# Final accumulation moved from the DRAM scratch `total` onto the output tensor, with bounds-checked indirect adds

A Trainium2 kernel in raw Bass, reviewed for correctness before it was run.

## The reference

~~~python
import numpy as np
import jax
import jax.numpy as jnp
def _softmax(x, axis=-1):
    return jax.nn.softmax(x, axis=axis)
def _gelu(x):
    return jax.nn.gelu(x, approximate=True)
def _silu(x):
    return jax.nn.silu(x)
def _sigmoid(x):
    return jax.nn.sigmoid(x)
def _layernorm(x, axis=-1, eps=1e-05):
    m = jnp.mean(x, axis=axis, keepdims=True)
    v = jnp.var(x, axis=axis, keepdims=True)
    return (x - m) / jnp.sqrt(v + eps)
def _scatter_add(tgt, idx, src, axis=0):
    return tgt.at[idx].add(src)
def _segment_sum(src, seg, n):
    return jax.ops.segment_sum(src, seg, n)
kernel_name = 'mk_gps_d1_gnn_r8_f39080'
def setup_inputs(seed: int=0):
    np.random.seed(seed)
    _w = jnp.asarray
    def _rec_inputs():
        import jax
        import jax.numpy as jnp
        _gk = jax.random.key(seed)
        x = -0.0003713 + 1 * jax.random.normal(jax.random.fold_in(_gk, 1), (6250, 256), jnp.float32)
        src = jax.random.randint(jax.random.fold_in(_gk, 2), (200000,), 0, 6250, jnp.int32)
        dst = jnp.minimum((6250 * jax.random.uniform(jax.random.fold_in(_gk, 3), (200000,)) ** 2.0).astype(jnp.int32), 49999)
        _o = jnp.argsort(dst, stable=True)
        src = src[_o]
        dst = dst[_o]
        edge_weight = jax.random.uniform(jax.random.fold_in(_gk, 12), (200000,), jnp.float32, 0.0, 0.999999)
        return (x, src, dst, edge_weight)
    x, src, dst, edge_weight = _rec_inputs()
    def _L0_gnn_setup():
        import jax, jax.numpy as jnp
        import numpy as np
        N_NODES = 6250
        N_EDGES = 100000
        D = 256
        key = jax.random.key(seed)
        k1, k2, k3, k4, k5, k6 = jax.random.split(key, 6)
        x = jax.random.normal(k1, (N_NODES, D), dtype=jnp.float32)
        edge_row = jax.random.randint(k2, (N_EDGES,), 0, N_NODES, dtype=jnp.int32)
        edge_col = jax.random.randint(k3, (N_EDGES,), 0, N_NODES, dtype=jnp.int32)
        edge_val = jax.random.uniform(k4, (N_EDGES,), dtype=jnp.float32)
        stdv = 1.0 / np.sqrt(D)
        weight = jax.random.uniform(k5, (D, D), minval=-stdv, maxval=stdv, dtype=jnp.float32)
        bias = jax.random.uniform(k6, (D,), minval=-stdv, maxval=stdv, dtype=jnp.float32)
        return {'x': x, 'edge_row': edge_row, 'edge_col': edge_col, 'edge_val': edge_val, 'weight': weight, 'bias': bias}
    _L0_gnn_all = _L0_gnn_setup()
    _L0_gnn_in = {k: v for k, v in _L0_gnn_all.items() if k in ('weight', 'bias')}
    del _L0_gnn_all
    def _L0_mix_setup():
        import jax, jax.numpy as jnp
        import numpy as np
        D_MODEL = 256
        NHEAD = 8
        D_HEAD = D_MODEL // NHEAD
        DIM_FF = 1024
        B, L = (4, 2048)
        LN_EPS = 1e-05
        def _layernorm(x, g, b):
            mu = jnp.mean(x, axis=-1, keepdims=True)
            var = jnp.mean((x - mu) ** 2, axis=-1, keepdims=True)
            return (x - mu) * jax.lax.rsqrt(var + LN_EPS) * g + b
        def _phi(x):
            return jnp.where(x > 0, x + 1.0, jnp.exp(x))
        key = jax.random.key(seed)
        ks = jax.random.split(key, 16)
        s_in = 1.0 / np.sqrt(D_MODEL)
        s_ff = 1.0 / np.sqrt(DIM_FF)
        inp = {'x': jax.random.normal(ks[0], (B, L, D_MODEL), dtype=jnp.float32), 'Wq': jax.random.normal(ks[1], (D_MODEL, D_MODEL), dtype=jnp.float32) * s_in, 'bq': jnp.zeros((D_MODEL,), jnp.float32), 'Wk': jax.random.normal(ks[2], (D_MODEL, D_MODEL), dtype=jnp.float32) * s_in, 'bk': jnp.zeros((D_MODEL,), jnp.float32), 'Wv': jax.random.normal(ks[3], (D_MODEL, D_MODEL), dtype=jnp.float32) * s_in, 'bv': jnp.zeros((D_MODEL,), jnp.float32), 'Wo': jax.random.normal(ks[4], (D_MODEL, D_MODEL), dtype=jnp.float32) * s_in, 'bo': jnp.zeros((D_MODEL,), jnp.float32), 'W1': jax.random.normal(ks[5], (D_MODEL, DIM_FF), dtype=jnp.float32) * s_in, 'b1': jnp.zeros((DIM_FF,), jnp.float32), 'W2': jax.random.normal(ks[6], (DIM_FF, D_MODEL), dtype=jnp.float32) * s_ff, 'b2': jnp.zeros((D_MODEL,), jnp.float32), 'ln1_g': jnp.ones((D_MODEL,), jnp.float32), 'ln1_b': jnp.zeros((D_MODEL,), jnp.float32), 'ln2_g': jnp.ones((D_MODEL,), jnp.float32), 'ln2_b': jnp.zeros((D_MODEL,), jnp.float32)}
        return inp
    _L0_mix_all = _L0_mix_setup()
    _L0_mix_in = {k: v for k, v in _L0_mix_all.items() if k in ('Wq', 'bq', 'Wk', 'bk', 'Wv', 'bv', 'Wo', 'bo', 'W1', 'b1', 'W2', 'b2', 'ln1_g', 'ln1_b', 'ln2_g', 'ln2_b')}
    del _L0_mix_all
    def _L0_ffn_setup():
        import jax, jax.numpy as jnp
        import numpy as np
        E = 8
        K = 2
        D = 256
        H = 512
        DOUT = 256
        EPS = 1e-05
        key = jax.random.key(seed)
        ks = jax.random.split(key, 9)
        s = 0.02
        return {'x': jax.random.normal(ks[0], (4, 1024, D), jnp.float32), 'gamma': 1.0 + 0.05 * jax.random.normal(ks[1], (D,), jnp.float32), 'beta': 0.05 * jax.random.normal(ks[2], (D,), jnp.float32), 'Wr': 0.01 * jax.random.normal(ks[3], (D, E), jnp.float32), 'br': jnp.zeros((E,), jnp.float32), 'W1': s * jax.random.normal(ks[4], (E, D, H), jnp.float32), 'b1': s * jax.random.normal(ks[5], (E, H), jnp.float32), 'W2': s * jax.random.normal(ks[6], (E, H, DOUT), jnp.float32), 'b2': s * jax.random.normal(ks[7], (E, DOUT), jnp.float32)}
    _L0_ffn_all = _L0_ffn_setup()
    _L0_ffn_in = {k: v for k, v in _L0_ffn_all.items() if k in ('gamma', 'beta', 'Wr', 'br', 'W1', 'b1', 'W2', 'b2')}
    del _L0_ffn_all
    return {'x': x, 'src': src, 'dst': dst, 'edge_weight': edge_weight, 'L0_gnn_weight': _L0_gnn_in['weight'], 'L0_gnn_bias': _L0_gnn_in['bias'], 'L0_mix_Wq': _L0_mix_in['Wq'], 'L0_mix_bq': _L0_mix_in['bq'], 'L0_mix_Wk': _L0_mix_in['Wk'], 'L0_mix_bk': _L0_mix_in['bk'], 'L0_mix_Wv': _L0_mix_in['Wv'], 'L0_mix_bv': _L0_mix_in['bv'], 'L0_mix_Wo': _L0_mix_in['Wo'], 'L0_mix_bo': _L0_mix_in['bo'], 'L0_mix_W1': _L0_mix_in['W1'], 'L0_mix_b1': _L0_mix_in['b1'], 'L0_mix_W2': _L0_mix_in['W2'], 'L0_mix_b2': _L0_mix_in['b2'], 'L0_mix_ln1_g': _L0_mix_in['ln1_g'], 'L0_mix_ln1_b': _L0_mix_in['ln1_b'], 'L0_mix_ln2_g': _L0_mix_in['ln2_g'], 'L0_mix_ln2_b': _L0_mix_in['ln2_b'], 'L0_ffn_gamma': _L0_ffn_in['gamma'], 'L0_ffn_beta': _L0_ffn_in['beta'], 'L0_ffn_Wr': _L0_ffn_in['Wr'], 'L0_ffn_br': _L0_ffn_in['br'], 'L0_ffn_W1': _L0_ffn_in['W1'], 'L0_ffn_b1': _L0_ffn_in['b1'], 'L0_ffn_W2': _L0_ffn_in['W2'], 'L0_ffn_b2': _L0_ffn_in['b2']}
def reference(x, src, dst, edge_weight, L0_gnn_weight, L0_gnn_bias, L0_mix_Wq, L0_mix_bq, L0_mix_Wk, L0_mix_bk, L0_mix_Wv, L0_mix_bv, L0_mix_Wo, L0_mix_bo, L0_mix_W1, L0_mix_b1, L0_mix_W2, L0_mix_b2, L0_mix_ln1_g, L0_mix_ln1_b, L0_mix_ln2_g, L0_mix_ln2_b, L0_ffn_gamma, L0_ffn_beta, L0_ffn_Wr, L0_ffn_br, L0_ffn_W1, L0_ffn_b1, L0_ffn_W2, L0_ffn_b2):
    import jax
    import jax.numpy as jnp
    def _L0_gnn_ref(x, edge_row, edge_col, edge_val, weight, bias):
        import jax, jax.numpy as jnp
        import numpy as np
        N_NODES = 6250
        N_EDGES = 100000
        D = 256
        support = x @ weight
        msgs = edge_val[:, None] * support[edge_col]
        agg = jax.ops.segment_sum(msgs, edge_row, num_segments=N_NODES)
        return jax.nn.relu(agg + bias + x)
    def _L0_mix_ref(x, Wq, bq, Wk, bk, Wv, bv, Wo, bo, W1, b1, W2, b2, ln1_g, ln1_b, ln2_g, ln2_b):
        import jax, jax.numpy as jnp
        import numpy as np
        D_MODEL = 256
        NHEAD = 8
        D_HEAD = D_MODEL // NHEAD
        DIM_FF = 1024
        B, L = (4, 2048)
        LN_EPS = 1e-05
        def _layernorm(x, g, b):
            mu = jnp.mean(x, axis=-1, keepdims=True)
            var = jnp.mean((x - mu) ** 2, axis=-1, keepdims=True)
            return (x - mu) * jax.lax.rsqrt(var + LN_EPS) * g + b
        def _phi(x):
            return jnp.where(x > 0, x + 1.0, jnp.exp(x))
        Bq, Lq, _ = x.shape
        q = (x @ Wq + bq).reshape(Bq, Lq, NHEAD, D_HEAD)
        k = (x @ Wk + bk).reshape(Bq, Lq, NHEAD, D_HEAD)
        v = (x @ Wv + bv).reshape(Bq, Lq, NHEAD, D_HEAD)
        q_phi = _phi(q)
        k_phi = _phi(k)
        kv = jnp.einsum('blhd,blhe->bhde', k_phi, v)
        k_sum = k_phi.sum(axis=1)
        z = 1.0 / (jnp.einsum('blhd,bhd->blh', q_phi, k_sum) + 1e-06)
        out = jnp.einsum('blhd,bhde,blh->blhe', q_phi, kv, z)
        out = out.reshape(Bq, Lq, D_MODEL) @ Wo + bo
        x = _layernorm(x + out, ln1_g, ln1_b)
        ff = jax.nn.relu(x @ W1 + b1) @ W2 + b2
        x = _layernorm(x + ff, ln2_g, ln2_b)
        return x
    def _L0_ffn_ref(x, gamma, beta, Wr, br, W1, b1, W2, b2):
        import jax, jax.numpy as jnp
        import numpy as np
        E = 8
        K = 2
        D = 256
        H = 512
        DOUT = 256
        EPS = 1e-05
        mu = jnp.mean(x, axis=-1, keepdims=True)
        var = jnp.mean(jnp.square(x - mu), axis=-1, keepdims=True)
        xn = (x - mu) * jax.lax.rsqrt(var + EPS) * gamma + beta
        logits = jnp.einsum('bsd,de->bse', xn, Wr) + br
        top_vals, top_idx = jax.lax.top_k(logits, K)
        w = jax.nn.softmax(top_vals, axis=-1)
        w_full = jnp.einsum('bsk,bske->bse', w, jax.nn.one_hot(top_idx, E, dtype=w.dtype))
        y = jnp.zeros(x.shape[:-1] + (DOUT,), x.dtype)
        for e in range(E):
            h = jax.nn.gelu(jnp.einsum('bsd,dh->bsh', xn, W1[e]) + b1[e], approximate=False)
            y_e = jnp.einsum('bsh,hd->bsd', h, W2[e]) + b2[e]
            y = y + y_e * w_full[..., e, None]
        return y
    xn = _layernorm(x, axis=-1)
    x = x + _L0_gnn_ref(xn, src, dst, edge_weight, L0_gnn_weight, L0_gnn_bias) + _L0_mix_ref(xn[None], L0_mix_Wq, L0_mix_bq, L0_mix_Wk, L0_mix_bk, L0_mix_Wv, L0_mix_bv, L0_mix_Wo, L0_mix_bo, L0_mix_W1, L0_mix_b1, L0_mix_W2, L0_mix_b2, L0_mix_ln1_g, L0_mix_ln1_b, L0_mix_ln2_g, L0_mix_ln2_b)[0]
    x = x + _L0_ffn_ref(_layernorm(x, axis=-1)[None], L0_ffn_gamma, L0_ffn_beta, L0_ffn_Wr, L0_ffn_br, L0_ffn_W1, L0_ffn_b1, L0_ffn_W2, L0_ffn_b2)[0]
    return x
_drawn_inputs = setup_inputs
def setup_inputs(seed=0):
    import zlib
    import numpy as np
    out = dict(_drawn_inputs(seed))
    spreads = {'L0_mix_bq': (0.0, 2.0),
     'L0_mix_bk': (0.0, 2.0),
     'L0_mix_bv': (0.0, 0.1),
     'L0_mix_bo': (0.0, 0.1),
     'L0_mix_b1': (0.0, 0.376),
     'L0_mix_b2': (0.0, 0.274),
     'L0_mix_ln1_g': (1.0, 0.2),
     'L0_mix_ln1_b': (0.0, 0.1),
     'L0_mix_ln2_g': (1.0, 0.2),
     'L0_mix_ln2_b': (0.0, 0.1),
     'L0_ffn_br': (0.0, 0.409)}
    factors = {'L0_gnn_bias': 6.044,
     'L0_mix_Wq': 8.0,
     'L0_mix_Wk': 8.0,
     'L0_mix_Wv': 8.0,
     'L0_ffn_gamma': 8.0,
     'L0_ffn_beta': 8.0,
     'L0_ffn_Wr': 4.198,
     'L0_ffn_W1': 2.955,
     'L0_ffn_b1': 22.764,
     'L0_ffn_W2': 2.87,
     'L0_ffn_b2': 21.729}
    for name, (base, spread) in spreads.items():
        noise = np.random.default_rng([zlib.crc32(name.encode()), seed]).standard_normal(out[name].shape)
        drawn = base * np.exp(spread * noise) if base else spread * noise
        out[name] = jnp.asarray(drawn.astype(out[name].dtype))
    for name, factor in factors.items():
        out[name] = (out[name] * factor).astype(out[name].dtype)
    return out
~~~

## The kernel before

This version passed the check below.

Parts that the change does not touch are left out, as marked.

~~~python
import concourse.bass as bass
from concourse import mybir
from contextlib import ExitStack
F32 = mybir.dt.float32
BF16 = mybir.dt.bfloat16
F16 = mybir.dt.float16
F32R = mybir.dt.float32r
I32 = mybir.dt.int32
I16 = mybir.dt.int16
U32 = mybir.dt.uint32
ALU = mybir.AluOpType
ACT = mybir.ActivationFunctionType
AX = mybir.AxisListType.X
ds = bass.ds
P = 128
N = 6250
NE = 200000
D = 256
KC = D // P
NH = 8
DH = D // NH
FF = 1024
FC = FF // P
E = 8
H = 512
HC = H // P
EPS = 1e-5
NB = -(-N // P)
LASTN = N - (NB - 1) * P
GB = 4
FULL = NB // GB
assert NB == FULL * GB + 1
EDGE_COLS = NE // P
TAILE = NE - P * EDGE_COLS
JT = 7
CH = 8
STREAMS = 2
BATCH = JT * CH
NQ = -(-(EDGE_COLS + 1) // BATCH)
ECP = NQ * BATCH
PAIRS = NQ // 2
assert NQ == 2 * PAIRS and PAIRS == FULL + 2
NOWHERE = 60 * P
KEPT = 14
RUN = 16
KP = 104
NF = 4
RECW = NF
MARK = 0x20002000
LOW_BITS = 0x1FFF9FFF
assert (JT * P + NB * (RUN - 1)) // RUN <= KP
DUP = JT
MROWS = NB + DUP
assert MROWS == 56
ROOM = STREAMS * (RUN - 1)
HALF = 8
UNITS = HALF // 2
NG = (NE + NB * (ROOM + P - 1)) // P
STEPS_G = -(-NG // HALF)
NG = STEPS_G * HALF
ROWS = 4
HOTS = 3
AHEAD_HOT = HOTS - 1
AHEAD_LOW = AHEAD_HOT + 1
WIN = 8
NWIN = -(-STEPS_G // WIN)
NPART = 4
WT = WIN * HALF
NSLOT = NG * P
assert NG % NPART == 0 and NG // NPART <= 512
ZERO_DMAS = 14
assert NSLOT * RECW % (P * ZERO_DMAS) == 0
ZW0 = NSLOT * RECW // (P * ZERO_DMAS)
DUMP = 2048
assert KP * RUN <= DUMP
KV_LAST = (NB - 1) * 5 // 6
BEGIN = KV_LAST + 2
EVERY = 12
LOADED = BEGIN + FULL * EVERY + 12
# ... lines 80 to 86 left out
TOPK = 2
PT = 2 * P
CAP = NB * P + PT
NPAIR = (TOPK * NB * P + E * (PT - 1)) // PT
ZW = D + E + 4
TOK = D + E
RING = 5
AHEAD = RING - 1
STEP = 4
LEAD = 4
STEPS = FULL + 2 - LEAD
LAST = STEPS * STEP
ZB = 3
assert TOPK * GB * P == STEP * PT
assert TOPK * GB * P * (STEPS + LEAD - 2) - E * (PT - 1) > PT * (LAST - 1)
assert LAST < NPAIR <= P
def wait(eng, sem, value, passed=None):
# ... lines 104 to 107 left out
class Chain:
    def __init__(self, eng, sem, passed=None):
        self.eng, self.sem, self.base, self.off, self.k, self.passed = eng, sem, 0, 0, 0, passed
    def __call__(self, ins, apart=False):
        self.k += 1
        ins.then_inc(self.sem, 1)
        (wait_apart if apart else wait)(self.eng, self.sem, self.off + (self.base + self.k), self.passed)
    def turn(self, i, per):
        self.base, self.off, self.k = self.base + self.k, i * per, 0
# ... lines 117 to 124 left out
        if chain is not None:
            chain.off, chain.k = i * per - first * per, 0
        body(i)
        if chain is not None:
            chain.end_turn(per)
    if chain is not None:
        chain.after(last - first, per)
def over_sort(eng, chain, per, body):
    half = KEPT // 2
    body(0, GB, GB, 2)
    over_turns(eng, chain, 1, half - 1, per, lambda i: body(i, GB, GB, 2))
    body(half - 1, GB, GB, 1)
    over_turns(eng, chain, half, FULL - 1, per, lambda i: body(i, GB, GB, 0))
    body(FULL - 1, GB, 1, 0)
    body(FULL, 1, 0, 0)
    body(FULL + 1, 0, 0, 0)
SORT_SEQ = 36
def program(nc, x, src, dst, edge_weight, gnn_w, gnn_b, Wq, bq, Wk, bk, Wv, bv, Wo, bo,
            W1, b1, W2, b2, ln1_g, ln1_b, ln2_g, ln2_b, gamma, beta, Wr, br, eW1, eb1, eW2, eb2, out):
    support = nc.dram_tensor("support", (NB * P, D), F32).ap()
    slots = nc.dram_tensor("slots", (NSLOT + STREAMS * DUMP, RECW), BF16).ap()
    xnb = nc.dram_tensor("xnb", (NB * P, D), F32).ap()
    resid = nc.dram_tensor("resid", (NB * P, D), F32).ap()
    routed = nc.dram_tensor("routed", (E * CAP + PT, ZW), F32).ap()
    total = nc.dram_tensor("total", (NB * P + PT, D), F32).ap()
    ctx = ExitStack()
    with ctx:
        def sem(name):
            return ctx.enter_context(nc.semaphore(name))
        def alloc(stack, name, shape, dt=F32):
            return stack.enter_context(nc.sbuf_tensor(name, shape, dt))
        ident = alloc(ctx, "ident", [P, P])
        iota_row = alloc(ctx, "iota_row", [P, P])
        ones = alloc(ctx, "ones", [P, P])
        eps_col = alloc(ctx, "eps_col", [P, 1])
        b1_cols = alloc(ctx, "b1_cols", [P, E, HC])
        ps = [ctx.enter_context(nc.psum_tensor(f"ps{i}", [P, 512], F32)) for i in range(8)]
        early = ExitStack()
        wg_sb = alloc(early, "wg_sb", [P, KC, D])
        wkv_sb = alloc(early, "wkv_sb", [P, KC, 2 * D])
        wq_sb = alloc(early, "wq_sb", [P, KC, D])
        wo_sb = alloc(early, "wo_sb", [P, KC, D])
        w1_sb = alloc(early, "w1_sb", [P, KC, FF])
        w2_sb = alloc(early, "w2_sb", [P, FC, D])
        bkv_b = alloc(early, "bkv_b", [P, 2 * D])
        row_b = alloc(early, "row_b", [P, 7, D])
        bq_col = alloc(early, "bq_col", [P, KC])
        b1_col = alloc(early, "b1_col", [P, FC])
        blockones = alloc(early, "blockones", [P, P])
# ... lines 174 to 209 left out
        rec = [alloc(sorting, f"rec{k}", [P, CH, RUN, RECW], BF16) for k in range(2)]
        st_pos = [alloc(sorting, f"st_pos{k}", [P, CH], I32) for k in range(2)]
        tot = alloc(sorting, "tot", [P, STREAMS, NB])
        gcount = alloc(sorting, "gcount", [P, NB])
        gint = alloc(sorting, "gint", [P, NB], I32)
        gbase = alloc(sorting, "gbase", [P, NB])
        runs = alloc(sorting, "runs", [P, CH + STREAMS, NB + 1])
        nrun = alloc(sorting, "nrun", [P, CH, NB + 1], I32)
        first = alloc(sorting, "first", [P, CH, NB + 1])
        shift = alloc(sorting, "shift", [P, CH, NB + 1])
        reach = alloc(sorting, "reach", [P, CH, NB + 1])
        top_shift = alloc(sorting, "top_shift", [P, CH])
        rank = alloc(sorting, "rank", [P, NB, CH], F16)
        pos_i = alloc(sorting, "pos_i", [P, BATCH], I32)
        low_i = alloc(sorting, "low_i", [P, BATCH], I32)
        low_b = alloc(sorting, "low_b", [P, BATCH], BF16)
        high_b = alloc(sorting, "high_b", [P, BATCH], BF16)
# ... lines 227 to 233 left out
        sorting.close()
        dest_i = alloc(early, "dest_i", [P, NG], I32)
        raws = [alloc(early, f"raws{a}", [P, WT, RECW], BF16) for a in range(2)]
        t_bits = alloc(early, "t_bits", [P, 3, WT], I32)
        t_dst = [alloc(early, f"t_dst{a}", [P, WT], I32) for a in range(2)]
        t_low = [alloc(early, f"t_low{a}", [P, WT], BF16) for a in range(2)]
        t_w = [alloc(early, f"t_w{a}", [P, WT]) for a in range(2)]
# ... lines 241 to 263 left out
        R = alloc(early, "R", [P, NB + 1, D])
# ... lines 265 to 270 left out
        tri_l = alloc(late, "tri_l", [P, P])
        tok_all = alloc(late, "tok_all", [P, NB], I32)
        part_col = alloc(late, "part_col", [P, 1])
        first_row = alloc(late, "first_row", [P, E])
        empty = alloc(late, "empty", [P, 2, ZW])
        zx = [alloc(late, f"zx{r}", [P, GB, ZW]) for r in range(ZB)]
        zT = alloc(late, "zT", [P, KC, GB * P])
# ... lines 278 to 291 left out
        posf = alloc(late, "posf", [P, TOPK, GB])
        pos_r = [alloc(late, f"pos_r{r}", [P, TOPK, GB], I32) for r in range(ZB)]
        tail_f = alloc(late, "tail_f", [P, E])
        tail_i = alloc(late, "tail_i", [P, E], I32)
        filled_i = alloc(late, "filled_i", [P, E], I32)
        taken = alloc(late, "taken", [P, E])
        ends = alloc(late, "ends", [P, E])
# ... lines 299 to 303 left out
        step_row = alloc(late, "step_row", [P, NPAIR - LAST])
        expert_i = alloc(late, "expert_i", [P, NPAIR], I32)
        row_i = alloc(late, "row_i", [P, NPAIR], I32)
        b1_sel = [alloc(late, f"b1_sel{q}", [P, HC]) for q in range(2)]
        y_w = [alloc(late, f"y_w{q}", [P, 2, D]) for q in range(2)]
        zt = [alloc(late, f"zt{r}", [P, 2, ZW]) for r in range(RING)]
        zt_t = [alloc(late, f"zt_t{q}", [P, KC, PT]) for q in range(2)]
        h_t = [alloc(late, f"h_t{q}", [P, HC, PT]) for q in range(2)]
        w1_sel = [alloc(late, f"w1_sel{q}", [P, KC * H]) for q in range(2)]
        b2_b = alloc(late, "b2_b", [P, E, D])
# ... lines 314 to 407 left out
        ztc_done = sem("ztc_done")
        logit_done = sem("logit_done")
        gap_done = sem("gap_done")
        exp_done = sem("exp_done")
        mask_done = sem("mask_done")
        rank_done = sem("rank_done")
        place_done = sem("place_done")
        const_l = sem("const_l")
        bias_in = sem("bias_in")
        cols_in = sem("cols_in")
        weights_in = sem("weights_in")
        picked = sem("picked")
        ztt_done = sem("ztt_done")
        w1_done = sem("w1_done")
        empty_in = sem("empty_in")
        tail_done = sem("tail_done")
        tail_sent = sem("tail_sent")
        map_done = sem("map_done")
        tz_done = sem("tz_done")
        up_done = sem("up_done")
        gelu_done = sem("gelu_done")
        down_done = sem("down_done")
        y_done = sem("y_done")
        y_added = sem("y_added")
        out_stored = sem("out_stored")
        scattered = [sem(f"scattered{k}") for k in range(2)]
        raw_in = [sem(f"raw_in{k}") for k in range(2)]
        gathered = [[sem(f"gathered{h}{q}") for q in range(UNITS)] for h in range(ROWS)]
        xb_in = [sem(f"xb_in{k}") for k in range(2)]
        y_in = [sem(f"y_in{k}") for k in range(3)]
        v_stored = [sem(f"v_stored{k}") for k in range(3)]
        z_sent = [sem(f"z_sent{k}") for k in range(ZB)]
        zt_in = [sem(f"zt_in{k}") for k in range(RING)]
        MIXW_DMAS = 18
        LATE_DMAS = 4
        SCAT_ALL = NQ * CH // STREAMS * 16
        STORES = 16 * (FULL + 1)
        EARLY = (3, 4, 6, 7)
        LATER = (5, 0, 1, 2)
        def flagged(q, k, kept):
            if kept:
                return flags[:, ds(q, 1), :].rearrange("p a (j b c) -> p (a j) b c", b=NB, c=CH)
            return onehot[k][:, :, :, :]
        def blocks(g):
            return GB if g < FULL else 1
        def stores_before(g, k):
            return 16 * len(range(k, g + 1, 3))
        def sends_before(g, k):
            return sum(16 * TOPK * blocks(n) for n in range(k, g + 1, ZB))
        def needed(k):
            return k + LEAD - 2 if k < STEPS else FULL
        block = ctx.enter_context(nc.Block())
        @block.sync
        def _(sp):
            split = P * EDGE_COLS
            sp.wait_ge(e_ready, 1)
            for buf, a in ((eb[:, :].bitcast(I32), src), (ea[:, :].bitcast(I32), dst), (ec[:, :], edge_weight)):
                sp.dma_start(buf[:, 0:EDGE_COLS], a[0:split].rearrange("(p j) -> p j", p=P)).then_inc(edges_in, 16)
                with nc.allow_non_contiguous_dma(reason="the edges left over, one a partition"):
                    sp.dma_start(buf[0:TAILE, EDGE_COLS:EDGE_COLS + 1], a[split:NE].rearrange("(p j) -> p j", j=1)).then_inc(edges_in, 16)
            def load_x(to, g, nb, done):
                if nb == GB:
                    sp.dma_start(to[:, :, :], x[ds(g * (GB * P), GB * P), :].rearrange("(t p) d -> p t d", p=P)).then_inc(done, 16)
                else:
                    sp.dma_start(to[0:LASTN, 0, :], x[FULL * GB * P:N, :]).then_inc(done, 16)
            load_x(xin, 0, GB, x_in)
            for w, a in ((wg_sb[:, :, :], gnn_w), (wkv_sb[:, :, 0:D], Wk), (wkv_sb[:, :, D:2 * D], Wv),
# ... lines 475 to 509 left out
            def load_rows(to, a, g, done):
                row = g * (GB * P)
                sp.dma_start(to[:, 0:blocks(g), :], a[row:row + blocks(g) * P, :].rearrange("(t p) d -> p t d", p=P)).then_inc(done, 16)
            def load_expert(e):
                for n, (w, chunks) in enumerate(((eW1, KC), (eW2, HC))):
# ... lines 515 to 530 left out
            def store_resid(g):
                row = g * (GB * P)
                sp.wait_ge(mix_done, g + 1)
                sp.dma_start(resid[row:row + blocks(g) * P, :].rearrange("(t p) d -> p t d", p=P),
                             fin[:, 0:blocks(g), :]).then_inc(resid_stored, 16)
            for s in range(STEPS_G + 2):
# ... lines 537 to 539 left out
                        sp.wait_ge(kxn_done, g)
                        load_x(xa, g, blocks(g), xa_in)
                    if b % GB == 0 and g == FULL + 1:
                        sp.wait_ge(kxn_done, g)
                        load_x(xa, 0, GB, xa_in)
                if s % WIN == 2 and s // WIN + 2 < NWIN:
                    load_slots(s // WIN + 2)
                for g in range(FULL + 1):
                    if local(g, s) == -1:
                        row = g * (GB * P)
                        sp.wait_ge(xnb_ready, g + 1)
                        sp.dma_start(xnb[row:row + blocks(g) * P, :].rearrange("(t p) d -> p t d", p=P),
                                     xb2[:, 0:blocks(g), :]).then_inc(xnb_stored, 16)
                        if g < FULL:
                            load_x(xa, g + 1, blocks(g + 1), xa_in)
                    if local(g, s) == 18 and g < FULL:
                        store_resid(g)
                        load_x(xf, g + 1, blocks(g + 1), xf_in)
                if s == LOADED + 1:
                    first_tail_loads()
            store_resid(FULL)
            def store_v(g):
                row = g * (GB * P)
                sp.wait_ge(v_done, g + 1)
                sp.dma_start(total[row:row + blocks(g) * P, :].rearrange("(t p) d -> p t d", p=P),
                             y[g % 3][:, 0:blocks(g), :]).then_inc(v_stored[g % 3], 16)
            def load_xb(g):
                if g <= FULL:
                    load_rows(xb[g % 2], xnb, g, xb_in[g % 2])
            def load_y(g):
                if g <= FULL:
                    sp.wait_ge(z_done, g - 2)
                    sp.wait_ge(v_stored[g % 3], stores_before(g - 3, g % 3))
                    load_rows(y[g % 3], resid, g, y_in[g % 3])
            store_v(0)
            load_xb(2)
            sp.wait_ge(resid_stored, STORES)
            sp.wait_ge(carried, NG)
            for e in LATER:
                load_expert(e)
            sp.dma_start(b2_b[:, :, :].rearrange("p e n -> p (e n)"), eb2.rearrange("e n -> (e n)").partition_broadcast(P)).then_inc(bias_in, 16)
            for g in range(1, LEAD):
                store_v(g)
                load_xb(g + 2)
                load_y(g + 2)
            def load_pair(i):
                if i % STEP == 0 and i <= LAST:
                    sp.wait_ge(map_done, i // STEP + 1)
                    for k in range(ZB):
                        sp.wait_ge(z_sent[k], sends_before(needed(i // STEP), k))
                    if i == LAST:
                        sp.wait_ge(empty_in, 32)
                        sp.wait_ge(tail_sent, 16 * E)
                if i >= RING:
                    sp.wait_ge(y_added, 32 * (i - RING + 1))
                row = sp.value_load(row_i[0:1, i:i + 1], min_val=0, max_val=E * CAP)
                sp.dma_start(zt[i % RING][:, :, :], routed[ds(row, PT), :].rearrange("(t p) c -> p t c", p=P)).then_inc(zt_in[i % RING], 16)
            for i in range(AHEAD):
                load_pair(i)
            for i in range(NPAIR):
                k, j = i // STEP, i % STEP
                if i + AHEAD < NPAIR:
                    load_pair(i + AHEAD)
                if i == 1:
                    store_v(LEAD)
                    load_xb(LEAD + 2)
                    load_y(LEAD + 2)
                if k + LEAD < FULL and j == 2:
                    store_v(k + LEAD + 1)
                    load_xb(k + LEAD + 3)
                    load_y(k + LEAD + 3)
            sp.wait_ge(y_added, 32 * NPAIR)
            sp.dma_start(out, total[0:N, :]).then_inc(out_stored, 16)
            sp.wait_ge(out_stored, 16)
        @block.gpsimd
        def _(pool):
            seq = Chain(pool, pool_seq)
            pool.memset(zeros[:, :], 0.0).then_inc(z_ready, 1)
            pool.memset(ones_bf[:, :], 1.0)
            seq(pool.memset(ones[:, :], 1.0))
            seq(pool.memset(blank[:, :, :], 0.0))
            pool.iota(blank[:, :, :].rearrange("p t c -> p (t c)").bitcast(I16).rearrange("p (t c) -> p t c", c=RECW)[:, :, RECW - 1],
                      [[1, ZW0 // RECW]], base=0, channel_multiplier=0).then_inc(z_ready, 1)
            pool.affine_select(out=tri_bf[:, :], in_=ones_bf[:, :], compare_op=ALU.is_gt, fill=0.0, base=0,
                               pattern=[[1, P]], channel_multiplier=-1)
            pool.iota(iota_row[:, :], [[1, P]], base=0, channel_multiplier=0, allow_small_or_imprecise_dtypes=True)
            pool.iota(k16[:, 1:2], [[0, 1]], base=0, channel_multiplier=RUN, allow_small_or_imprecise_dtypes=True)
            pool.iota(k16[:, 0:1], [[0, 1]], base=0, channel_multiplier=1, allow_small_or_imprecise_dtypes=True)
            pool.iota(iota_b[:, :, :], [[1, NB], [0, CH]], base=0, channel_multiplier=0,
                      allow_small_or_imprecise_dtypes=True).then_inc(consts, 1)
            pool.affine_select(out=ident[:, :], in_=ones[:, :], compare_op=ALU.is_equal, fill=0.0, base=0,
                               pattern=[[-1, P]], channel_multiplier=1)
            pool.iota(iota_k[:, :, :], [[RUN, KP], [0, CH]], base=0, channel_multiplier=0, allow_small_or_imprecise_dtypes=True)
            pool.iota(iota_r[:, :, :], [[1, RUN], [0, CH]], base=0, channel_multiplier=0, allow_small_or_imprecise_dtypes=True)
            pool.memset(before[:, :, :, :], 0.0)
            seq(pool.memset(fresh[:, :, :], 1.0))
            for j in range(1, JT):
                pool.memset(before[:, j, 0:j, :], 1.0)
# ... lines 638 to 648 left out
            def scatter(q, k):
                wait_apart(pool, idx_done, q + 1, pool_passed)
                for c in range(CH):
# ... lines 652 to 656 left out
                    pool.indirect_dma_start(
                        out=slots, out_offset=bass.IndirectOffsetOnAxis(ap=st_pos[k][0:KP, c:c + 1], axis=0),
                        in_=rec[k][0:KP, c, :, :].rearrange("p r f -> p (r f)"), in_offset=None).then_inc(scattered[s], 16)
            def pair(i, nb, nxt, kept):
                for k in range(2):
# ... lines 662 to 667 left out
            pool.iota(iota_x[:, :, :], [[1, P], [0, HALF]], base=0, channel_multiplier=0, allow_small_or_imprecise_dtypes=True)
            pool.iota(iota_g, [[1, NG]], base=0, channel_multiplier=0, allow_small_or_imprecise_dtypes=True).then_inc(iota_done, 1)
            for s in range(STEPS_G):
                a, h = s // WIN % 2, s % ROWS
                if s % WIN == 0:
                    pool.wait_ge(dst_done, s // WIN + 1)
                for j in range(HALF):
                    if j % 2 == 0 and s >= ROWS:
                        pool.wait_ge(summed, (s - ROWS) * UNITS + j // 2 + 1)
                    col = s % WIN * HALF + j
                    pool.indirect_dma_start(
                        out=rows[h][:, j, :], out_offset=None, in_=support,
                        in_offset=bass.IndirectOffsetOnAxis(ap=t_dst[a][:, col:col + 1], axis=0)).then_inc(gathered[h][j // 2], 16)
            pool.wait_ge(ff2_done, FULL + 1)
            seq(pool.memset(empty[:, :, :], 0.0))
            pool.affine_select(out=tri_l[:, :], in_=ones[:, :], compare_op=ALU.is_gt, fill=0.0, base=0,
                               pattern=[[1, P]], channel_multiplier=-1)
            for t in range(2):
                pool.iota(empty[:, t, TOK:TOK + 1].bitcast(I32), [[0, 1]], base=NB * P + t, channel_multiplier=2)
            pool.iota(tok_all[:, :], [[P, NB]], base=0, channel_multiplier=1)
            pool.iota(part_col[:, :], [[0, 1]], base=0, channel_multiplier=2, allow_small_or_imprecise_dtypes=True)
            seq(pool.iota(first_row[:, :], [[CAP, E]], base=0, channel_multiplier=0, allow_small_or_imprecise_dtypes=True))
            pool.sem_inc(const_l, 1)
            pool.dma_start(routed[E * CAP:E * CAP + PT, :].rearrange("(t p) c -> p t c", p=P), empty[:, :, :]).then_inc(empty_in, 16)
            pool.dma_start(total[NB * P:NB * P + PT, :].rearrange("(p t) d -> p t d", t=2), empty[:, :, 0:D]).then_inc(empty_in, 16)
            def send(g, first, last):
                pool.wait_ge(place_done, g + 1)
                for n in range(first, min(last, TOPK * blocks(g))):
                    j, m = n // TOPK, n % TOPK
                    pool.indirect_dma_start(
                        out=routed, out_offset=bass.IndirectOffsetOnAxis(ap=pos_r[g % ZB][:, m, j:j + 1], axis=0),
                        in_=zx[g % ZB][:, j, :], in_offset=None).then_inc(z_sent[g % ZB], 16)
            def send_tails(first, last):
                pool.wait_ge(tail_done, 1)
                for e in range(first, last):
                    pool.indirect_dma_start(
                        out=routed, out_offset=bass.IndirectOffsetOnAxis(ap=tail_i[:, e:e + 1], axis=0),
                        in_=empty[:, :, :].rearrange("p t c -> p (t c)"), in_offset=None).then_inc(tail_sent, 16)
            def add_pair(i):
                if i % STEP == 0 and i <= LAST:
                    for k in range(3):
                        pool.wait_ge(v_stored[k], stores_before(needed(i // STEP), k))
                if i == 0:
                    pool.wait_ge(empty_in, 32)
                if i:
                    pool.wait_ge(y_added, 32 * i)
                pool.wait_ge(y_done, i + 1)
                for t in range(2):
                    pool.indirect_dma_start(
                        out=total, out_offset=bass.IndirectOffsetOnAxis(ap=zt[i % RING][:, t, TOK:TOK + 1].bitcast(I32), axis=0),
                        in_=y_w[i % 2][:, t, :], in_offset=None, compute_op=ALU.add).then_inc(y_added, 16)
            for g in range(LEAD - 1):
                send(g, 0, TOPK * GB)
            for i in range(NPAIR):
                k, j = i // STEP, i % STEP
                if i == 0:
                    send(LEAD - 1, 0, 4)
                if i == 1:
                    send(LEAD - 1, 4, 8)
                if j == 3 and k + LEAD <= FULL:
                    send(k + LEAD, 0, 4)
                if j == 0 and k and k + LEAD - 1 < FULL:
                    send(k + LEAD - 1, 4, 8)
                if j == 3 and k + LEAD == FULL:
                    send_tails(0, 4)
                if j == 0 and k + LEAD - 1 == FULL:
                    send_tails(4, E)
                add_pair(i)
        @block.tensor
        def _(pe):
            pe.wait_ge(consts, 1)
            pe.wait_ge(z_ready, 1)
            counts = ps[7][:, 0:NB * CH]
            pe.matmul(counts, lhsT=zeros[:, 0:P], rhs=zeros[:, 0:NB * CH], start=True, stop=False)
            def flat(q, k, j, kept):
                return flagged(q, k, kept)[:, j, :, :].rearrange("p b c -> p (b c)")
            def add_counts(i, kept):
                for k in range(2):
                    pe.wait_ge(oh_done, i * 2 + (k + 1))
                    for j in range(JT):
                        last = pe.matmul(counts, lhsT=ones_bf[:, :], rhs=flat(i * 2 + k, k, j, kept), start=False, stop=False, skip_group_check=True)
                    last.then_inc(oh_read, 1)
            over_turns(pe, None, 0, KEPT // 2, 0, lambda i: add_counts(i, True))
            over_turns(pe, None, KEPT // 2, PAIRS, 0, lambda i: add_counts(i, False))
            pe.matmul(counts, lhsT=zeros[:, 0:P], rhs=zeros[:, 0:NB * CH], start=False, stop=True).then_inc(tot_done, 1)
            pe.wait_ge(consts, 2)
            pe.wait_ge(gspan_done, 1)
# ... lines 755 to 844 left out
            def accumulate(b):
                n = P if b < NB - 1 else LASTN
                pe.wait_ge(kphi_done, b + 1)
                for c in range(KC):
                    last = pe.matmul(ps[7][:, c * (P + 4):c * (P + 4) + P + 1], lhsT=kphi[0:n, b % 2, c * P:(c + 1) * P],
                                     rhs=vaug[0:n, b % 2, c, 0:P + 1], start=False, stop=False, skip_group_check=True)
                last.then_inc(acc_done, 1)
            def query(n, nb):
                T = nb * P
# ... lines 854 to 859 left out
            def attention(n, nb, prev):
                T = nb * P
# ... lines 862 to 877 left out
            def hidden(n, nb, chunks):
                T = nb * P
# ... lines 880 to 888 left out
            def contracted(n, j, nb):
# ... lines 890 to 894 left out
                if j == nb - 1:
                    last.then_inc(ff2_done, 1)
            pe.matmul(ps[7][:, 0:2 * (P + 4)], lhsT=ones[:, :], rhs=nought[:, 0:2 * (P + 4)], start=True, stop=False)
            turn_keys(0)
            for s in range(STEPS_G):
# ... lines 900 to 906 left out
                if s == KV_LAST + 1:
                    accumulate(NB - 1)
                    pe.matmul(ps[7][:, 0:2 * (P + 4)], lhsT=ones[:, :], rhs=nought[:, 0:2 * (P + 4)],
                              start=False, stop=True).then_inc(kvacc_done, 1)
                for g in range(FULL + 1):
                    l, nb = local(g, s), blocks(g)
# ... lines 913 to 920 left out
                    if l == -1:
                        pe.wait_ge(xn2_done, g + 1)
                        if g:
                            pe.wait_ge(relu_done, g * FC)
                        else:
                            pe.wait_ge(ktrc_done, FULL + 1)
                        transposes(nb, xn, (4, 5), tr2_done)
# ... lines 928 to 949 left out
            def ranked(g, nb):
                pe.wait_ge(mask_done, g + 1)
                row = either[:, 0:nb, :].rearrange("p t e -> p (t e)")
                pe.matmul(ps[7][:, 0:nb * E], lhsT=tri_l[:, :], rhs=row, start=True, stop=True)
                pe.matmul(ps[7][:, GB * E:(GB + nb) * E], lhsT=ones[:, :], rhs=row, start=True, stop=True).then_inc(rank_done, 1)
            pe.wait_ge(late_in, 16 * LATE_DMAS)
            pe.wait_ge(const_l, 1)
# ... lines 957 to 968 left out
            def tz(i):
                pe.wait_ge(zt_in[i % RING], 16 * (i // RING + 1))
                pe.wait_ge(ztt_done, i)
                for c in range(KC):
                    for t in range(2):
                        last = pe.transpose(ps[0][:, c * PT + t * P:c * PT + (t + 1) * P], zt[i % RING][:, t, c * P:(c + 1) * P], ident[:, :])
                last.then_inc(tz_done, 1)
            def up(i):
# ... lines 977 to 982 left out
                for half in range(2):
                    if i:
                        pe.wait_ge(gelu_done, (i - 1) * 2 + half + 1)
                    for f in range(2 * half, 2 * half + 2):
                        for c in range(KC):
                            last = pe.matmul(ps[1 + half][:, f % 2 * PT:(f % 2 + 1) * PT],
                                             lhsT=w1_sel[q][:, c * H + f * P:c * H + (f + 1) * P],
                                             rhs=zt_t[q][:, c, :], start=(c == 0), stop=(c == KC - 1))
# ... lines 991 to 1020 left out
        def _(act):
# ... lines 1022 to 1029 left out
            def copy_transposed(n, nb, banks, wait, to, done):
                T = nb * P
# ... lines 1032 to 1141 left out
            def turned(g):
                T = blocks(g) * P
# ... lines 1144 to 1172 left out
            def gelu(i):
# ... lines 1174 to 1177 left out
                for half in range(2):
                    act.wait_ge(up_done, i * 2 + half + 1)
                    for f in range(2 * half, 2 * half + 2):
                        last = act.activation(h_t[q][:, f, :], ps[1 + half][:, f % 2 * PT:(f % 2 + 1) * PT], ACT.Gelu,
                                              bias=b1_sel[q][:, f:f + 1])
                    last.then_inc(gelu_done, 1)
# ... lines 1184 to 1211 left out
        def _(dve):
            seq = Chain(dve, dve_seq, dve_passed)
            srci, dsti, shifted = [e[:, :].bitcast(I32) for e in (eb, ea, ed)]
            dve.memset(srci[:, EDGE_COLS:ECP], NOWHERE)
            dve.memset(dsti[:, EDGE_COLS:ECP], 0)
            dve.memset(ec[:, EDGE_COLS:ECP], 0.0).then_inc(e_ready, 1)
            dve.memset(eps_col[:, :], EPS)
            dve.wait_ge(edges_in, 16 * 6)
            weight = ec[:, :].bitcast(I32)
            seq(dve.tensor_scalar(out=shifted, in0=srci, scalar1=7, scalar2=None, op0=ALU.logical_shift_right))
            seq(dve.tensor_copy(out=bkt[:, :], in_=shifted))
# ... lines 1223 to 1234 left out
            dve.wait_ge(consts, 1)
            def flag(q, k, n, kept=False):
                if not kept:
                    dve.wait_ge(oh_read, n - 1)
# ... lines 1239 to 1244 left out
            seq(dve.tensor_reduce(out=tot[:, :, :], in_=ps[7][:, 0:NB * CH].rearrange("p (b i s) -> p s b i", i=CH // STREAMS, s=STREAMS),
                                  axis=AX, op=ALU.add))
            seq(dve.tensor_tensor(out=gcount[:, :], in0=tot[:, 0, :], in1=tot[:, 1, :], op=ALU.add))
            seq(dve.tensor_scalar(out=gint[:, :], in0=gcount[:, :], scalar1=float(ROOM + P - 1), scalar2=None, op0=ALU.add))
# ... lines 1249 to 1262 left out
            def locate(q, k):
# ... lines 1264 to 1280 left out
                seq(dve.scalar_tensor_tensor(out=reach[:, :, :], in0=first[:, :, :], scalar=k16[:, 0:1], in1=shift[:, :, :],
                                             op0=ALU.is_le, op1=ALU.mult))
                seq(dve.tensor_reduce(out=top_shift[:, :], in_=reach[:, :, :], axis=AX, op=ALU.max))
                if not (isinstance(q, int) and q < 2):
                    for s in range(STREAMS):
# ... lines 1286 to 1288 left out
            def position(q, k, kept):
# ... lines 1290 to 1298 left out
                with nc.allow_low_precision(reason="whole numbers below 2048"):
                    seq(dve.tensor_reduce(out=pos_i[:, :].rearrange("p (j c) -> p j c", c=CH),
                                          in_=marks[:, :, 0:7, :].rearrange("p j b c -> p j c b"), axis=AX, op=ALU.add))
                seq(dve.tensor_scalar(out=low_i[:, :], in0=pos_i[:, :], scalar1=RUN - 1, scalar2=None, op0=ALU.bitwise_and))
                dve.tensor_tensor(out=high_b[:, :], in0=pos_i[:, :], in1=low_i[:, :], op=ALU.subtract)
# ... lines 1304 to 1352 left out
            def close_keys():
# ... lines 1354 to 1362 left out
                last.then_inc(kvbd_done, 1)
            def wide(row, nb):
                return row_b[:, row:row + 1, :].to_broadcast([P, nb, D])
            def convert(w):
                a, n = w % 2, min(WT, NG - w * WT)
                words = raws[a][:, :, :].rearrange("p t c -> p (t c)").bitcast(I32).rearrange("p (t c) -> p t c", c=2)
                w_word, word = words[:, 0:n, 0], words[:, 0:n, 1]
                bits = [t_bits[:, k, 0:n] for k in range(3)]
                weight = t_w[a][:, 0:n].bitcast(I32)
                dve.wait_ge(raw_in[a], w // 2 * 16 + 16)
                if w >= 2:
# ... lines 1374 to 1433 left out
            def queries(n, nb):
                T = nb * P
# ... lines 1436 to 1446 left out
            def weigh_heads(n, nb, step):
                T = nb * P
                if step == 0:
# ... lines 1450 to 1453 left out
                    dve.reciprocal(out=attnT[:, 0, 0:T], in_=attnT[:, 0, 0:T])
                else:
                    seq(dve.reciprocal(out=attnT[:, 1, 0:T], in_=attnT[:, 1, 0:T]))
                    for hh in range(KC):
# ... lines 1458 to 1499 left out
            for s in range(STEPS_G):
# ... lines 1501 to 1512 left out
                for g in range(FULL + 1):
# ... lines 1514 to 1519 left out
                    if l == 14:
                        dve.wait_ge(fin_read, g + 1)
                        moments(fin, nb, fmv, var2_done)
                    if l == (17 if g < FULL else 16):
                        finish(g, nb)
                    if l == -2:
# ... lines 1526 to 1691 left out
            def weigh(i, e):
                q = i % 2
                dve.wait_ge(down_done, i + 1)
                if i >= 2:
                    dve.wait_ge(y_added, 32 * (i - 1))
                seq(dve.tensor_tensor(out=y_w[q][:, :, :], in0=ps[3][:, :].rearrange("p (t d) -> p t d", d=D),
                                      in1=b2_b[:, ds(e, 1), :].to_broadcast([P, 2, D]), op=ALU.add))
# ... lines 1699 to 1731 left out
_OUT = ("out", (N, D))
_NAMES = ["x", "src", "dst", "edge_weight", "L0_gnn_weight", "L0_gnn_bias", "L0_mix_Wq", "L0_mix_bq", "L0_mix_Wk",
# ... lines 1734 to 1736 left out
def kernel(**inputs):
# ... lines 1738 to 1742 left out
    for name in _NAMES:
        a = np.ascontiguousarray(inputs[name])
        arrays["in_" + name] = a
        args.append(nc.dram_tensor("in_" + name, a.shape, mybir.dt.from_np(a.dtype), kind="ExternalInput").ap())
    out = nc.dram_tensor(_OUT[0], _OUT[1], F32, kind="ExternalOutput").ap()
# ... lines 1748 to 1751 left out
~~~

## The change

The kernel used to build its result in a padded DRAM scratch, `total`, and copy it to `out` in one large DMA at the end. This version drops the scratch and that copy: `store_v` writes the residual rows straight into `out`, and the experts' indirect accumulating DMAs add onto the same rows. Padding tokens, which used to land in spare rows of `total`, are now discarded by `bounds_check=N - 1, oob_is_err=False`. The zero fill of those spare rows goes too, along with the `out_stored` semaphore.

~~~diff
--- before.py
+++ after.py
@@ -145,9 +145,8 @@
     slots = nc.dram_tensor("slots", (NSLOT + STREAMS * DUMP, RECW), BF16).ap()
     xnb = nc.dram_tensor("xnb", (NB * P, D), F32).ap()
     resid = nc.dram_tensor("resid", (NB * P, D), F32).ap()
     routed = nc.dram_tensor("routed", (E * CAP + PT, ZW), F32).ap()
-    total = nc.dram_tensor("total", (NB * P + PT, D), F32).ap()
     ctx = ExitStack()
     with ctx:
         def sem(name):
             return ctx.enter_context(nc.semaphore(name))
@@ -428,9 +427,8 @@
         gelu_done = sem("gelu_done")
         down_done = sem("down_done")
         y_done = sem("y_done")
         y_added = sem("y_added")
-        out_stored = sem("out_stored")
         scattered = [sem(f"scattered{k}") for k in range(2)]
         raw_in = [sem(f"raw_in{k}") for k in range(2)]
         gathered = [[sem(f"gathered{h}{q}") for q in range(UNITS)] for h in range(ROWS)]
         xb_in = [sem(f"xb_in{k}") for k in range(2)]
@@ -560,10 +558,13 @@
             store_resid(FULL)
             def store_v(g):
                 row = g * (GB * P)
                 sp.wait_ge(v_done, g + 1)
-                sp.dma_start(total[row:row + blocks(g) * P, :].rearrange("(t p) d -> p t d", p=P),
-                             y[g % 3][:, 0:blocks(g), :]).then_inc(v_stored[g % 3], 16)
+                if g < FULL:
+                    sp.dma_start(out[row:row + GB * P, :].rearrange("(t p) d -> p t d", p=P),
+                                 y[g % 3][:, :, :]).then_inc(v_stored[g % 3], 16)
+                else:
+                    sp.dma_start(out[row:N, :], y[g % 3][0:LASTN, 0, :]).then_inc(v_stored[g % 3], 16)
             def load_xb(g):
                 if g <= FULL:
                     load_rows(xb[g % 2], xnb, g, xb_in[g % 2])
             def load_y(g):
@@ -608,10 +609,8 @@
                     store_v(k + LEAD + 1)
                     load_xb(k + LEAD + 3)
                     load_y(k + LEAD + 3)
             sp.wait_ge(y_added, 32 * NPAIR)
-            sp.dma_start(out, total[0:N, :]).then_inc(out_stored, 16)
-            sp.wait_ge(out_stored, 16)
         @block.gpsimd
         def _(pool):
             seq = Chain(pool, pool_seq)
             pool.memset(zeros[:, :], 0.0).then_inc(z_ready, 1)
@@ -688,9 +687,8 @@
             pool.iota(part_col[:, :], [[0, 1]], base=0, channel_multiplier=2, allow_small_or_imprecise_dtypes=True)
             seq(pool.iota(first_row[:, :], [[CAP, E]], base=0, channel_multiplier=0, allow_small_or_imprecise_dtypes=True))
             pool.sem_inc(const_l, 1)
             pool.dma_start(routed[E * CAP:E * CAP + PT, :].rearrange("(t p) c -> p t c", p=P), empty[:, :, :]).then_inc(empty_in, 16)
-            pool.dma_start(total[NB * P:NB * P + PT, :].rearrange("(p t) d -> p t d", t=2), empty[:, :, 0:D]).then_inc(empty_in, 16)
             def send(g, first, last):
                 pool.wait_ge(place_done, g + 1)
                 for n in range(first, min(last, TOPK * blocks(g))):
                     j, m = n // TOPK, n % TOPK
@@ -707,16 +705,17 @@
                 if i % STEP == 0 and i <= LAST:
                     for k in range(3):
                         pool.wait_ge(v_stored[k], stores_before(needed(i // STEP), k))
                 if i == 0:
-                    pool.wait_ge(empty_in, 32)
+                    pool.wait_ge(empty_in, 16)
                 if i:
                     pool.wait_ge(y_added, 32 * i)
                 pool.wait_ge(y_done, i + 1)
                 for t in range(2):
                     pool.indirect_dma_start(
-                        out=total, out_offset=bass.IndirectOffsetOnAxis(ap=zt[i % RING][:, t, TOK:TOK + 1].bitcast(I32), axis=0),
-                        in_=y_w[i % 2][:, t, :], in_offset=None, compute_op=ALU.add).then_inc(y_added, 16)
+                        out=out, out_offset=bass.IndirectOffsetOnAxis(ap=zt[i % RING][:, t, TOK:TOK + 1].bitcast(I32), axis=0),
+                        in_=y_w[i % 2][:, t, :], in_offset=None, bounds_check=N - 1, oob_is_err=False,
+                        compute_op=ALU.add).then_inc(y_added, 16)
             for g in range(LEAD - 1):
                 send(g, 0, TOPK * GB)
             for i in range(NPAIR):
                 k, j = i // STEP, i % STEP
~~~

## The check

The check is the build for the chip, then a run in the instruction-level simulator with its race detector on. The run must end, and the outputs must be finite and agree with the reference within bounds. The ways it can end:

A. it passes
B. a data race: two accesses to the same memory (SBUF, PSUM or DRAM) that nothing orders, a PSUM bank conflict among them
C. a semaphore race: a wait that different increments can meet, or an increment or clear that is not ordered with a wait and can change what the wait sees
D. deadlock or hang: instructions wait on each other for ever, whether the build finds the cycle, the simulator stops, or the run times out
E. NaN or inf turns up in an output or on the way
F. wrong values: finite, but they differ from the reference by more than the check allows
G. a read of memory that was never written or still holds another tile's data, or an access out of bounds
H. the build refuses the kernel: no space, an operand or instruction that the hardware rules do not allow, or a check of the builder such as low-precision accumulation
I. the chip stops the program with an error

## The review, before the run

Sizes: N = 6250, NB = 49, NB·P = 6272, LASTN = 106, FULL = 12, STEPS = 10, LAST = 40. NPAIR = (12544 + 2040) // 256 = 56. RING = 5 and AHEAD = 4.

**Stores into `out`.** For g < 12, `store_v` writes 512 rows, and the last of these groups ends at row 6144. For g = 12 it writes `out[row:N, :]`, which is 106 rows, from `y[g % 3][0:LASTN, 0, :]`. Shapes match and nothing passes row 6249. Each branch still adds 16 to `v_stored[g % 3]`, so `stores_before` holds for `load_y` and `add_pair`.

**Store before add.** `add_pair` still waits on `v_stored[k]` for groups up to `needed(i // STEP)`. From i = 40 this is FULL, and `store_v(12)` is issued in trip i = 30 (k = 7, j = 2). Every accumulated row has been stored first. The row addresses are those used in `total`, so no new race appears.

**Add against add.** `pool.wait_ge(y_added, 32 * i)` still serialises pairs. The two DMAs within a pair name different tokens, as before.

**Padding tokens.** The `empty` rows carry tokens from 6272 upward, and the last block's padding carries 6250 to 6271. All exceed `N - 1` and are skipped. The spare rows of `total` are no longer needed, so removing their zero fill is sound for values.

**End of program.** SP waits for `y_added` to reach 32·56. That covers the adds, and the adds cover the stores through `v_stored`. Dropping `out_stored` is safe.

**Semaphore `empty_in`.** This is the doubtful place. It had two increments of 16 on the Pool queue: the fill of `routed[E * CAP:E * CAP + PT, :]` and the fill of `total[NB * P:...]`. The second is deleted, so the semaphore now tops out at 16 in the code shown.

There are two waits on it. The one in `add_pair` was lowered to `pool.wait_ge(empty_in, 16)`. The other is on SP, in `load_pair`:

`if i == LAST: sp.wait_ge(empty_in, 32)`

No hunk of the diff touches that line. The store hunk ends at `load_xb`/`load_y`, and the next SP hunk starts at the last lines of the pair loop.

The wait is reached. `load_pair(40)` is called from trip i = 36, because 36 + AHEAD = 40 < 56. It enters the outer branch, since 40 % 4 == 0 and 40 <= LAST. The `map_done` and `z_sent` waits before it are unchanged. SP then waits for 32 while the semaphore stays at 16, and no later instruction raises it.

Consequences: `zt_in[0]` never receives pair 40, so the tensor engine stops in `tz(40)` at `pe.wait_ge(zt_in[i % RING], ...)`. `y_done` never reaches 41, Pool stops in `add_pair(40)`, and `y_added` never reaches 32·56. Every engine ends up waiting and the run cannot finish.

The only rescue would be another increment of `empty_in` in lines left out. The old count of 32 equals exactly the two old DMAs, so a third is improbable.

**What could fail earlier.** The build could object to `bounds_check` together with `compute_op=ALU.add`, though both are plain arguments of an indirect DMA on the Pool queue, where accumulation is allowed. Wrong values or out-of-range handling would show only after pair 40, because padding is expected only in the pairs from LAST on.

Least trust: `sp.wait_ge(empty_in, 32)` in `load_pair`.

Chances: A 3%, B 1%, C 1%, D 91%, E 0.5%, F 1%, G 1%, H 1%, I 0.5%.

Forecast: D

## The result

The version deadlocked.

~~~text
DeadlockException: Deadlock detected!
simulate(): machine quiescent with 5 timeline(s) still parked — deadlock:
  core 0 I-1003: parked on SemWait { wait: SyncWait { sync_type: semaphore, id: 203, ant_name: Some("empty_in"), wait_mode: sem_ge_imm, wait_value: Some(32), wait_reg: None }, receive_overhead_ns: 0 }
  core 0 I-17896: parked on SemWait { wait: SyncWait { sync_type: semaphore, id: 244, ant_name: Some("zt_in0"), wait_mode: sem_ge_imm, wait_value: Some(144), wait_reg: None }, receive_overhead_ns: 12 }
  core 0 I-23505: parked on SemWait { wait: SyncWait { sync_type: semaphore, id: 207, ant_name: Some("tz_done"), wait_mode: sem_ge_imm, wait_value: Some(41), wait_reg: None }, receive_overhead_ns: 4 }
  core 0 I-58968: parked on SemWait { wait: SyncWait { sync_type: semaphore, id: 210, ant_name: Some("down_done"), wait_mode: sem_ge_imm, wait_value: Some(39), wait_reg: None }, receive_overhead_ns: 11 }
  core 0 I-8399: parked on SemWait { wait: SyncWait { sync_type: semaphore, id: 211, ant_name: Some("y_done"), wait_mode: sem_ge_imm, wait_value: Some(39), wait_reg: None }, receive_overhead_ns: 8 }
  The program has branches, so an instruction said to be still to come may never run.
  Core 0: SP is stuck at I-1003 (EventSemaphore, just before kernel.py:596): empty_in (Sem203) is 16 and must be >= 32. Everything found on this core that adds to it has run; PL I-7719 (DMACopy, kernel.py:690) is the last in program order.
  Core 0: PL is stuck at I-8399 (RegisterMove, just before kernel.py:714): y_done (Sem211) is 38 and must be >= 39. DVE I-58984 (TensorScalarPtr, kernel.py:1699) would add 1, but comes 6 instructions after I-58968, where DVE is stuck; 17 more instructions would add to it.
  Core 0: ACT is stuck at I-23505 (EventSemaphore, just before kernel.py:1171): tz_done (Sem207) is 40 and must be >= 41. PE I-17900 (Matmult, kernel.py:973) would add 1, but comes 4 instructions after I-17896, where PE is stuck; 15 more instructions would add to it.
  Core 0: DVE is stuck at I-58968 (EventSemaphore, just before kernel.py:1696): down_done (Sem210) is 38 and must be >= 39. PE I-17936 (Matmult, kernel.py:998) would add 1, but comes 17 instructions after I-17896, where PE is stuck; 17 more instructions would add to it.
  Core 0: PE is stuck at I-17896 (EventSemaphore, just before kernel.py:973): zt_in0 (Sem244) is 128 and must be >= 144. SP I-1017 (DMACopy, kernel.py:597) would add 16, but comes 5 instructions after I-1003, where SP is stuck; 3 more instructions would add to it.
~~~

## The repair

A later version passed the same check. Against the failing version:

~~~diff
--- before.py
+++ after.py
@@ -583,19 +583,19 @@
                 store_v(g)
                 load_xb(g + 2)
                 load_y(g + 2)
             def load_pair(i):
                 if i % STEP == 0 and i <= LAST:
                     sp.wait_ge(map_done, i // STEP + 1)
                     for k in range(ZB):
                         sp.wait_ge(z_sent[k], sends_before(needed(i // STEP), k))
                     if i == LAST:
-                        sp.wait_ge(empty_in, 32)
+                        sp.wait_ge(empty_in, 16)
                         sp.wait_ge(tail_sent, 16 * E)
                 if i >= RING:
                     sp.wait_ge(y_added, 32 * (i - RING + 1))
                 row = sp.value_load(row_i[0:1, i:i + 1], min_val=0, max_val=E * CAP)
                 sp.dma_start(zt[i % RING][:, :, :], routed[ds(row, PT), :].rearrange("(t p) c -> p t c", p=P)).then_inc(zt_in[i % RING], 16)
             for i in range(AHEAD):
                 load_pair(i)
             for i in range(NPAIR):
                 k, j = i // STEP, i % STEP
~~~

## Why

The failing version deletes one of two increments of `empty_in` and lowers only one of the two waits that counted both.

**Before the change.** Two Pool fills each raised `empty_in` by 16. One wrote `routed[E * CAP:E * CAP + PT, :]`, the other wrote `total[NB * P:NB * P + PT, :]`. Two places waited for the sum of 32: Pool in `add_pair` at `i == 0`, and SP in `load_pair` at `i == LAST`.

**After the change.** The fill of `total` is gone with `total`. Pool's wait became `pool.wait_ge(empty_in, 16)`. SP's `sp.wait_ge(empty_in, 32)` stayed. The tool says that `empty_in` "is 16 and must be >= 32", that everything found that adds to it has run, and that the last is the DMA at kernel.py:690.

**When SP arrives.** LAST is STEPS · STEP = 10 · 4 = 40. With AHEAD = 4, SP calls `load_pair(40)` in trip 36. On SP the wait on `empty_in` stands before the `sp.dma_start(zt[i % RING]...)` of that call, so pair 40 is never loaded.

**How the others park.** Each engine below waits for an increment that a parked engine has yet to make.

- PE waits in `tz(40)`, at `pe.wait_ge(zt_in[i % RING], 16 * (i // RING + 1))`. That needs 16 · 9 = 144 on `zt_in0`, which holds 128 from the eight loads for i = 0, 5, ..., 35. The missing 16 comes from SP's load, which stands after SP's wait.
- ACT needs `tz_done` at 41. The tool places PE's increment after PE's parked wait.
- DVE needs `down_done` at 39, which is `weigh(38)`. PE's matmul for it comes 17 instructions after PE's parked wait.
- Pool needs `y_done` at 39, which is `add_pair(38)`. DVE's increment comes after DVE's parked wait.

This is not a circle. SP waits for an increment that no instruction makes, and the other four wait behind it: PE on SP, ACT and DVE on PE, and Pool on DVE. Pairs 0 to 37 had been added: `add_pair(38)` passes `y_added >= 32 * 38` before it waits for `y_done`. That agrees with the 18 DVE increments the tool lists as still to come, since 56 − 38 = 18.

**The repair.** Its only line changes SP's wait from 32 to 16, and the version then passed. This cures the fault. The one remaining increment belongs to the fill of the `routed` region that `load_pair` may read, since `max_val=E * CAP` lets a pair start there. The full 16 still means that this fill has completed. The other half of the old 32 guarded spare rows of a tensor that no longer exists.

**What has no part in it.** The stores into `out`, the `bounds_check=N - 1, oob_is_err=False` arguments, the removal of `out_stored` and the lowered wait in `add_pair` are all unchanged by the repair and present in the version that passed. SP's next wait, on `tail_sent`, is not a second fault: Pool issues all eight tail DMAs by trip 36, before the `add_pair(38)` where it stopped.

**Not settled.** No run isolates the bounds-checked accumulate. That it is sound in the simulator is inferred from the repaired version passing as a whole. Restoring a second increment of `empty_in` instead of lowering the wait would also satisfy the count, but was not run.

## On a chip

The kernel would hang on a chip too, because SP waits for a semaphore value that no instruction in the program can produce. The Trainium skill's page "Debugging Trainium Hangs" counts unsatisfiable semaphore waits among the usual causes of a kernel hang, and describes the execute ending in a timeout (`NRT_TIMEOUT`, or status 1204). This rests on that page and on the code; it was not run on a chip.

## The review in hindsight

The review was right in letter and cause. The deciding step was to take the semaphore whose increment was deleted, list every wait on it, and compare the hunks with that list: "No hunk of the diff touches that line." It then showed that the wait is reached, through `load_pair(40)` in trip 36, and followed the stall to `zt_in[0]` and `tz(40)`. The tool confirms each of these.

One detail was wrong. The review wrote that "Pool stops in `add_pair(40)`". The run shows Pool waiting for `y_done` at 39, which is `add_pair(38)`, and DVE waiting for `down_done` at 39. PE reaches `tz(40)` before it issues the down projection of pair 38, so the stall arrives two pairs earlier on DVE and Pool. PE's pair loop is among the lines left out, so this order could not be read. The safer statement was that Pool stops at or before pair 40. The forecast did not depend on it.

Its other clearances are consistent with the repaired version, which kept all of that code and passed: the stores into `out`, the order of stores before adds, the skipped padding tokens and the removal of `out_stored`.

## What to carry to other kernels

When a change deletes an instruction that increments a semaphore, list every wait on that semaphore across all engines and recompute each threshold, including the waits that no hunk shows. A wait guarded by a condition such as `if i == LAST` can hide the mismatch until late in the run: here 38 of 56 pairs had been added before everything stopped. Lower a threshold only after naming which completion it still guards, as the fill of `routed` does here with its full 16.
